# A change to a kernel

A Trainium2 kernel in raw Bass. Each change is traced through the code before it is run; then its result is given, and at the end why.

## The inputs

From the reference program:

~~~python
kernel_name = 'mk_decoder_postln_d2_seqx_r8_2ffb65'
~~~

The reference program's inputs, by name, type and shape:

~~~text
x: float32 [2, 256, 512]
ctx_4096: float32 [2, 512, 512]
mask_1x1xSxS2_ff0: float32 [1, 1, 256, 512]
L0_attn_wq: float32 [4096, 512]
L0_attn_wk: float32 [1024, 512]
L0_attn_wv: float32 [1024, 512]
L0_attn_wo: float32 [512, 4096]
L0_xattn_x1_scale: float32 [1]
L0_xattn_x1_zp: float32 [1]
L0_xattn_x2_scale: float32 [1]
L0_xattn_x2_zp: float32 [1]
L0_ffn_W_res: float32 [16, 512]
L0_ffn_W_pre: float32 [4, 512]
L0_ffn_W_post: float32 [4, 512]
L0_ffn_H_res_base: float32 [4, 4]
L0_ffn_H_pre_base: float32 [4]
L0_ffn_H_post_base: float32 [4]
L0_ffn_gate: float32 [1]
L0_ffn_W_branch: float32 [128, 128]
L1_attn_Wq: float32 [4096, 512]
L1_attn_Wk: float32 [1024, 512]
L1_attn_Wv: float32 [1024, 512]
L1_attn_Wo: float32 [512, 4096]
L1_attn_Wg: float32 [4096, 512]
L1_attn_Win: float32 [32, 512]
L1_attn_dt_bias: float32 [32]
L1_attn_A_log_bias: float32 [32]
L1_attn_gnorm_w: float32 [128]
L1_xattn_Wq: float32 [4096, 512]
L1_xattn_Wk: float32 [1024, 512]
L1_xattn_Wv: float32 [1024, 512]
L1_xattn_Wo: float32 [512, 4096]
L1_xattn_q_norm_w: float32 [128]
L1_xattn_k_norm_w: float32 [128]
L1_ffn_weight: float32 [512, 512]
L1_ffn_bias: float32 [512]
L1_ffn_lora_A: float32 [3, 16, 512]
L1_ffn_lora_B: float32 [3, 512, 16]
L1_ffn_lora_start_indices: int32 [4]
~~~

## The kernel

This version passes the check below. Parts that the changes do not touch are left out, as marked.

~~~python
from contextlib import ExitStack
import math
import concourse.bass as bass
from concourse import mybir
F32 = mybir.dt.float32
F32R = mybir.dt.float32r
BF16 = mybir.dt.bfloat16
I32 = mybir.dt.int32
ALU = mybir.AluOpType
ACT = mybir.ActivationFunctionType
AX = mybir.AxisListType
P = 128
B, L, D = 2, 256, 512
T = B * L
NT = T // P
KC = D // P
C = 512
CT = C // P
HD = 128
NG, GH = 8, 4
STEPS = GH * B
# ... lines 22 to 25 left out
SINK_BLOCK = 10
TAU = 0.1
STREAMS = 4
LORA, RANK = 3, 16
ROUND = 12582912.0
def decoder_kernel(nc, a, out):
    sems = {}
    with ExitStack() as ctx:
# ... lines 34 to 37 left out
        def over(name, shape, host, skip=0):
            return nc.alloc_sbuf_tensor_at(name, shape, F32R, offset=address[host] + skip)
        def sem(name):
            if name not in sems:
                sems[name] = ctx.enter_context(nc.semaphore(name))
            return sems[name]
        def due(value):
            return not isinstance(value, int) or value > 0
        x = sb("x", [P, NT, D])
        xT = sb("xT", [P, KC, T])
        wq = [sb(f"wq{i}", [P, KC, GH * HD]) for i in range(2)]
        wkv = [sb(f"wkv{i}", [P, KC, 2 * HD]) for i in range(2)]
        wo = [sb(f"wo{i}", [P, GH, D]) for i in range(2)]
        wg = [sb(f"wg{i}", [P, KC, GH * HD]) for i in range(2)]
# ... lines 52 to 54 left out
        attT = [sb(f"attT{i}", [P, GH, T]) for i in range(2)]
# ... lines 56 to 59 left out
        ident = sb("ident", [P, P])
# ... lines 61 to 70 left out
        half = sb("half", [P, NT])
        bank = [ctx.enter_context(nc.psum_tensor(f"bank{i}", [P, 512], F32)) for i in range(8)]
        q2 = sb("q2", [P, B * CT, D])
# ... lines 74 to 76 left out
        gate = sb("gate", [P, 4])
# ... lines 78 to 88 left out
        cols = sb("cols", [P, 10, NG * GH])
        gc = [sb(f"gc{i}", [P, 10, GH]) for i in range(2)]
        win = sb("win", [P, KC, NG * GH])
        hvec = sb("hvec", [NG * GH, 6])
        lower = sb("lower", [P, P])
        ones = sb("ones", [P, P])
        dvec = sb("dvec", [P, 4])
        yss = [sb(f"yss{i}", [P, 3, GH]) for i in range(2)]
        amask = sb("amask", [P, 2, C])
# ... lines 98 to 101 left out
        low = sb("low", [64, T])
# ... lines 103 to 105 left out
        sig = [sb(f"sig{i}", [P, GH * HD]) for i in range(2)]
        ysq = sb("ysq", [P, 2, GH * HD], BF16)
        def groups(engine, body, count=NG):
            for g in range(2):
                body(g, g)
            with engine.Fori(1, count // 2) as i:
                for p in range(2):
                    body(2 * i + p, p)
        def piped_groups(engine, body):
            for g in range(2):
                body(g, g, False)
            with engine.Fori(1, NG // 2 - 1) as i:
                for p in range(2):
                    body(2 * i + p, p, False)
            for g in range(NG - 2, NG):
                body(g, g % 2, g == NG - 1)
# ... lines 122 to 146 left out
        def product(eng, dst, lhs, rhs, start, stop):
            (a_high, a_low), (b_high, b_low) = lhs, rhs
            eng.matmul(dst, a_high, b_high, start=start, stop=False)
            eng.matmul(dst, a_low, b_high, start=False, stop=False)
            return eng.matmul(dst, a_high, b_low, start=False, stop=stop)
        def split(pool, high, low, t, ready):
            one = ones[:, 0:1].broadcast_to([P, t.shape[2]])
            for c in range(t.shape[1]):
                last = pool.tensor_tensor(high[:, c, :], t[:, c, :], one, ALU.mult)
            last.then_inc(sem("split"), 1)
            pool.wait_ge(sem("split"), ready - 1)
            for c in range(t.shape[1]):
                last = pool.tensor_tensor(low[:, c, :], t[:, c, :], high[:, c, :].bitcast(F32), ALU.subtract)
            last.then_inc(sem("split"), 1)
        def project_split(eng, dst, w, cols, rhs, done):
            for c in range(KC):
                last = product(eng, dst, (w[0][:, c, cols], w[1][:, c, cols]), (rhs[0][c][:, :], rhs[1][c][:, :]),
                               c == 0, c == KC - 1)
            last.then_inc(sem(done), 1)
        def out_split(eng, l, dst, t, heads, w):
            cols = slice(t * P, (t + 1) * P)
            for h in heads:
                last = product(eng, dst[:, :], (att_high[:, h, cols], att_low[:, h, cols]),
                               (w[0][:, h, :], w[1][:, h, :]), h == 0, h == GH - 1)
            if heads[-1] == GH - 1:
                last.then_inc(sem(f"{l}_out"), 1)
        def project(eng, dst, w, cols, rhs, done=None):
            for c in range(KC):
                last = eng.matmul(dst, w[:, c, cols], rhs[:, c, :], start=(c == 0), stop=(c == KC - 1))
            if done:
                last.then_inc(sem(done), 1)
        def out_mm(eng, l, p, dst, t, heads, cnt=None):
            for h in heads:
                last = eng.matmul(dst[:, :], attT[p][:, h, t * P:(t + 1) * P], wo[p][:, h, :],
                                  start=(h == 0), stop=(h == GH - 1))
            if heads[-1] == GH - 1:
                last.then_inc(sem(f"{l}_out"), 1)
# ... lines 184 to 189 left out
        def load_group(sp, l, g, p, extra=(), before=()):
            for name, per in before:
                sp.wait_ge(sem(name), per * (NG - 1 + g))
            for name, dst, src, used, per in (("wkv", wkv, a[f"{l}_wkv"], "kvdone", 1),
                                              ("wq", wq, a[f"{l}_wq"], "proj", 5), *extra,
                                              ("wo", wo, a[f"{l}_wo"], "out", 4)):
                if due(per * (g - 1)):
                    sp.wait_ge(sem(f"{l}_{used}"), per * (g - 1))
                sp.dma_start(dst[p][:, :, :], src[bass.ds(g, 1)].rearrange("a p c n -> (a p) c n"))\
                  .then_inc(sem(f"{l}_{name}{p}"), 16)
        att_high = over("att_high", [P, GH, T], "attT0")
        att_low = over("att_low", [P, GH, T], "attT1")
        wq_high = [over(f"wq_high{i}", [P, KC, GH * HD], f"wg{i}") for i in range(2)]
        wq_low = [over(f"wq_low{i}", [P, KC, GH * HD], f"wq{i}") for i in range(2)]
        wo_low = [over(f"wo_low{i}", [P, GH, D], f"wo{i}") for i in range(2)]
        l0_wo_high = over("l0_wo_high", [P, GH, D], "wg1")
        l0_wk = [over(f"l0_wk{i}", [P, KC, HD], f"kT{i}", T * 4) for i in range(2)]
        l0_xT = ([over(f"l0_xT_high{c}", [P, T], host, at) for c, (host, at) in
# ... lines 208 to 214 left out
        L0_SPLIT = 46
        def l0_tensor(pe):
# ... lines 217 to 219 left out
                pe.wait_ge(sem("split"), l0_wk_ready(n))
# ... lines 221 to 223 left out
            def value(n, p):
# ... lines 225 to 227 left out
                for t in range(NT):
                    for c in range(KC):
                        last = pe.matmul(bank[2][:, t * P:(t + 1) * P], xT[:, c, t * P:(t + 1) * P],
                                         wkv[p][:, c, HD:2 * HD], start=(c == 0), stop=(c == KC - 1))
# ... lines 232 to 238 stand in the diff
                    pe.wait_ge(sem("l0_unproj"), 5 * n + h)
                project_split(pe, bank[(h + 1) % 2][:, :], (wq_high[0], wq_low[p]),
                              slice(h * HD, (h + 1) * HD), l0_xT, "l0_proj")
            def body(g, p, last):
# ... lines 243 to 257 left out
                def turn_probs(s):
# ... lines 259 to 262 left out
                    src = prob[s % 2][:, 0, :]
                    for at in (0, P, 2 * P):
                        done = pe.transpose(dst[:, at:at + P], src[:, at:at + P], ident[:, :])
# ... lines 266 to 272 left out
                        pe.wait_ge(sem("att_low"), 8 * g + s - 1)
# ... lines 274 to 308 left out
                pe.wait_ge(sem("split"), l0_wo_ready(g, last))
                pe.wait_ge(sem("l0_scaled"), 8 * g + 8)
                pe.wait_ge(sem("att_low"), 8 * g + 6)
# ... lines 312 to 314 left out
                pe.wait_ge(sem("att_low"), 8 * g + 8)
                out_split(pe, "l0", bank[3], 0, [3], w)
                out_split(pe, "l0", bank[4], 1, [3], w)
# ... lines 318 to 324 stand in the diff
                query(0, 0, h)
            pe.wait_ge(sem("ld_const"), 6 * 16)
            piped_groups(nc.tensor, body)
        def l0_scalar(act):
            def value(n, p):
                act.wait_ge(sem("l0_kvdone"), n + 1)
# ... lines 331 to 334 left out
            def body(g, p, last):
                def exps(s):
# ... lines 337 to 339 left out
                    for n, (at, to) in enumerate(((0, P), (P, 3 * P))):
                        done = act.activation(prob[s % 2][:, 0, at:to], logit[s % 2][:, 0, at:to], ACT.Exp,
# ... lines 342 to 367 left out
                    act.wait_ge(sem("l0_out"), 4 * g)
# ... lines 369 to 383 left out
                pair(turned, 3)
# ... lines 385 to 394 stand in the diff
                rope_psum_copies(act, "l0", 0, h + 1, bank[(h + 1) % 2])
            piped_groups(nc.scalar, body)
        def l0_gpsimd(pool):
            def split_keys(n, p, ready):
                if due(8 * (n - p) + 16):
                    pool.wait_ge(sem(f"l0_wkv{p}"), 8 * (n - p) + 16)
                if due(5 * (n - 1) + 1):
                    pool.wait_ge(sem("l0_proj"), 5 * (n - 1) + 1)
                split(pool, l0_wk[0], l0_wk[1], wkv[p][:, :, 0:HD], ready)
            def body(g, p, last):
# ... lines 405 to 409 left out
                        pool.wait_ge(sem("l0_proj"), 5 * n)
# ... lines 411 to 414 left out
                    pool.wait_ge(sem("l0_out"), 4 * g)
# ... lines 416 to 431 left out
        def l0_vector(dve):
            def body(g, p, last):
# ... lines 434 to 452 left out
                def rest(s):
                    h, b = s // B, s % B
                    dve.wait_ge(sem("l0_headed"), 8 * g + s + 1)
                    at = (slice(None), h, slice(b * L, (b + 1) * L))
                    dve.tensor_tensor(att_low[at], bank[7 if s % 2 == 0 else 2][:, 0:L],
                                      att_high[at].bitcast(F32), ALU.subtract).then_inc(sem("att_low"), 1)
# ... lines 459 to 494 left out
                quantise(3)
# ... lines 496 to 508 stand in the diff
                rope_sum(dve, "l0", 0, h + 1, qT[0][:, h, :])
# ... lines 510 to 512 left out
            dve.tensor_scalar(gate[:, 1:2], gate[:, 0:1], -1.0, 80.0, ALU.mult, ALU.min).then_inc(sem("quant"), 1)
            piped_groups(nc.vector, body)
        TURN_BANKS = [5, 6, 7, 2]
        def ln_vector(dve, n, after=None):
# ... lines 517 to 531 left out
            pool.wait_ge(sem("half"), 1)
# ... lines 533 to 540 left out
        def ln_split(dve, n):
            for t in range(NT):
                dve.wait_ge(sem("ln_xT"), NT * n + t + 1)
# ... lines 544 to 550 stand in the diff
                dst = xT[:, :, t * P:(t + 1) * P] if high is None else high[:, :, t * P:(t + 1) * P]
                act.activation(dst,
                               bank[TURN_BANKS[t]][:, :].rearrange("p (c t) -> p c t", c=KC), ACT.Copy)\
                   .then_inc(sem("ln_xT"), 1)
        def fake_quant(eng, t, k, done, seen=0):
            s, z, r = quant[:, 2 * k:2 * k + 1], quant[:, 2 * k + 1:2 * k + 2], quant[:, 4 + k:5 + k]
            src, dst = t if isinstance(t, tuple) else (t, t)
# ... lines 558 to 564 left out
        def cross_vector(dve):
            q1 = attT[0]
            for t in range(NT):
                dve.wait_ge(sem("ln_xT"), t + 1)
                cols = slice(t * P, (t + 1) * P)
# ... lines 570 to 586 left out
                pe.wait_ge(sem("ln_xT"), NT * 1 + t + 1)
# ... lines 588 to 606 left out
        def step(dve, ins):
            tally[0] += 1
            ins.then_inc(sem("vector_step"), 1)
            dve.wait_ge(sem("vector_step"), tally[0])
# ... lines 611 to 712 left out
        def sink_rounds(eng, who, r0, n, h4=None, over_rows=None, over_cols=None):
# ... lines 714 to 766 left out
        def row(k):
            return qT[k // 4][0:NG * GH, k % 4, :]
# ... lines 769 to 771 left out
        def decay(b, blk):
# ... lines 773 to 792 stand in the diff
            act.activation(row(4), row(2), ACT.Ln).then_inc(sem("dt_scalar"), 1)
            act.wait_ge(sem("dt_vector"), 3)
            for b in range(B):
                last = act.activation(row(7)[:, b * L:b * L + P], row(6)[:, b * L:b * L + P], ACT.Exp, scale=-1.0,
# ... lines 797 to 809 stand in the diff
            dve.wait_ge(sem("dt_vector"), 2)
            step(dve, dve.scalar_tensor_tensor(row(3), row(2), -1.0, row(1), ALU.add, ALU.subtract))
            step(dve, dve.scalar_tensor_tensor(row(3), row(0), 0.0, row(3), ALU.max, ALU.subtract))
            dve.wait_ge(sem("dt_scalar"), 3)
# ... lines 814 to 820 left out
            dve.wait_ge(sem("dt_scalar"), 4)
            for b in range(B):
# ... lines 823 to 828 stand in the diff
                    sp.wait_ge(sem("l1_dexp"), 2 * (g - 1))
                src = a["g_rows"][bass.ds(GH * g, GH), b * L:(b + 1) * L]
                sp.dma_start(grow(b, p), src.unsqueeze(0).broadcast_to([P, GH, L])).then_inc(sem(f"l1_rows{b}{p}"), 16)
        def l1_tensor(pe):
            def body(g, p):
                turn = 8 * (g - p) + 16
# ... lines 835 to 841 stand in the diff
                    else:
# ... lines 843 to 850 stand in the diff
                        if due(6 * g + 3 * (b - 1) + n + 1):
# ... lines 852 to 855 left out
                def outputs(b):
                    pe.wait_ge(sem("l1_v"), g + 1)
                    for c in range(2):
                        n = 2 * b + c
                        pe.wait_ge(sem("l1_w"), 6 * g + 3 * b + (1 if c == 0 else 3))
                        if due(4 * g + n - 1):
                            pe.wait_ge(sem("l1_z"), 4 * g + n - 1)
                        for h in range(GH):
                            hs = slice(h * P, (h + 1) * P)
                            last = pe.matmul(bank[6 + c][:, hs], decay(b, c)[:, hs], v[p][:, 2 * b, :],
                                             start=True, stop=(c == 0))
                            if c:
                                last = pe.matmul(bank[6 + c][:, hs], decay(b, 2)[:, hs], v[p][:, 2 * b + 1, :],
                                                 start=False, stop=True)
# ... lines 870 to 900 stand in the diff
# ... lines 901 to 907 left out
# ... lines 908 to 927 stand in the diff
                        act.wait_ge(sem("l1_y"), 4 * (g - 1) + 2 * b + 2)
# ... lines 929 to 931 left out
                    act.activation(decay(b, 2), decay(b, 2), ACT.Exp).then_inc(sem("l1_dexp"), 1)
                def sigmoid(t):
                    s = sig[t % 2]
                    act.wait_ge(sem("l1_gclamp"), 4 * g + t + 1)
# ... lines 936 to 942 stand in the diff
                    act.activation(s[:, :], s[:, :], ACT.Exp, scale=-1.0).then_inc(sem("l1_sig"), 1)
                def squares(n):
                    act.wait_ge(sem("l1_y"), 4 * g + n + 1)
                    if due(4 * g + n - 1):
                        act.wait_ge(sem("l1_yrms"), 4 * g + n - 1)
                    for h in range(GH):
                        last = act.activation(ysq[:, n % 2, h * P:(h + 1) * P], bank[6 + n % 2][:, h * P:(h + 1) * P],
                                              ACT.Square, accum_out=yss[n % 2][:, 0, h:h + 1])
# ... lines 951 to 957 stand in the diff
                act.wait_ge(sem("l1_kvdone"), g + 1)
                if due(4 * (g - 1)):
                    act.wait_ge(sem("l1_y"), 4 * (g - 1))
                act.activation(v[p][:, 0:NT, :].rearrange("p a b -> p (a b)"), bank[2][:, :], ACT.Copy)\
                   .then_inc(sem("l1_v"), 1)
# ... lines 963 to 999 stand in the diff
                    dve.wait_ge(sem(f"l1_rows{b}{p}"), 8 * (g - p) + 16)
                    if due(4 * (g - 1) + 2 * b + 2):
                        dve.wait_ge(sem("l1_y"), 4 * (g - 1) + 2 * b + 2)
                    for c in range(2):
                        for h in range(GH):
                            last = dve.scalar_tensor_tensor(decay(b, 2 * c)[:, h * P:(h + 1) * P],
                                                            grow(b, p)[:, h, c * P:(c + 1) * P],
                                                            gc[p][:, 2 * b + c, h:h + 1], lower[:, :],
                                                            ALU.subtract, ALU.add)
# ... lines 1009 to 1017 stand in the diff
                    for n, col in enumerate((4 + 2 * b, 8 + b, 5 + 2 * b)):
# ... lines 1019 to 1025 left out
                def mean(n):
                    dve.wait_ge(sem("l1_ysq"), 4 * g + n + 1)
                    dve.tensor_scalar(yss[n % 2][:, 1, :], yss[n % 2][:, 0, :], 1.0 / HD, 1e-5,
                                      ALU.mult, ALU.add).then_inc(sem("l1_ymean"), 1)
# ... lines 1030 to 1041 stand in the diff
                dve.wait_ge(sem("l1_gc"), g + 1)
# ... lines 1043 to 1050 left out
                clamp(1)
# ... lines 1052 to 1066 stand in the diff
            dve.wait_ge(sem("rows_out"), 16)
            groups(nc.vector, body)
        KV_BANKS = [2, 7]
# ... lines 1070 to 1079 left out
                    sp.wait_ge(sem("kv_proj"), 4 * g + 4)
# ... lines 1081 to 1090 left out
        def kv_tensor(pe):
            def body(g, p):
                pe.wait_ge(sem(f"kv_w{p}"), 8 * (g - p) + 16)
                weights = kT[p][:, :].rearrange("p (c n) -> p c n", c=KC)
                for n in range(4):
                    if due(4 * g + n - 1):
                        pe.wait_ge(sem("kv_copied"), 4 * g + n - 1)
                    for i in range(2):
                        t = 2 * n + i
                        for c in range(KC):
                            last = pe.matmul(bank[KV_BANKS[n % 2]][:, i * 256:(i + 1) * 256],
                                             wg[t // CT][:, c, t % CT * P:(t % CT + 1) * P], weights[:, c, :],
                                             start=(c == 0), stop=(c == KC - 1))
                    last.then_inc(sem("kv_proj"), 1)
# ... lines 1105 to 1107 left out
        def kv_copy(act, unit):
            g, n = unit // 4, unit % 4
            p = g % 2
            act.wait_ge(sem("kv_proj"), unit + 1)
            if n == 0 and g >= 2:
                act.wait_ge(sem(f"kv_out{p}"), 32 * (g // 2))
            src = bank[KV_BANKS[n % 2]][:, :].rearrange("p (t c) -> p t c", t=2)
            for dst, at in ((logit, 0), (prob, HD)):
# ... lines 1116 to 1126 stand in the diff
        def x_load(sp, g, p, first=False):
            def source(name):
                return a[name][bass.ds(g, 1)]
            if first:
                sp.wait_ge(sem("l1_rope"), 5 * NG)
                sp.wait_ge(sem("l1_out"), 4 * (NG - 1 + g))
            if due(2 * (g - 1)):
                sp.wait_ge(sem("x_kturn"), 2 * (g - 1))
            for half_ in range(2):
                sp.dma_start(raw_keys(p, half_)[:, :],
                             source("kv_keys")[:, :, half_ * 512:(half_ + 1) * 512].rearrange("a p n -> (a p) n"))\
                  .then_inc(sem(f"x_keys{p}"), 16)
            if due(4 * (g - 1)):
                sp.wait_ge(sem("x_proj"), 4 * (g - 1))
            sp.dma_start(wq[p][:, :, :], source("x_wq").rearrange("a p c n -> (a p) c n"))\
              .then_inc(sem(f"x_wq{p}"), 16)
            if due(8 * (g - 1)):
                sp.wait_ge(sem("x_value"), 8 * (g - 1))
            sp.dma_start(flat(v[p]), source("kv_values").rearrange("a p n -> (a p) n")).then_inc(sem(f"x_values{p}"), 16)
            if due(4 * (g - 1)):
                sp.wait_ge(sem("x_out"), 4 * (g - 1))
            sp.dma_start(wo[p][:, :, :], source("x_wo").rearrange("a p c n -> (a p) c n"))\
              .then_inc(sem(f"x_wo{p}"), 16)
        def x_wo_ready(g, last_group=False):
            return X_SPLIT + 4 * g + (4 if last_group else 6)
        def x_wq_ready(n):
            return X_SPLIT + (2 if isinstance(n, int) and n == 0 else 4 * n)
        def x_tensor(pe):
            def query(n, p, h):
                if h == 0:
                    pe.wait_ge(sem("split"), x_wq_ready(n))
# ... lines 1158 to 1181 left out
            def body(g, p, last_group):
                n, turn = g + 1, 8 * (g - p) + 16
# ... lines 1184 to 1213 left out
                        pe.wait_ge(sem("att_low"), X_LOW + 8 * g + s - 1)
# ... lines 1215 to 1243 left out
                pe.wait_ge(sem("split"), x_wo_ready(g, last_group))
                pe.wait_ge(sem("x_scaled"), 16 * g + 16)
                pe.wait_ge(sem("att_low"), X_LOW + 8 * g + 6)
# ... lines 1247 to 1249 left out
                pe.wait_ge(sem("att_low"), X_LOW + 8 * g + 8)
# ... lines 1251 to 1341 left out
            pool.wait_ge(sem("l1_gate"), 4 * (NG - 1))
# ... lines 1343 to 1375 left out
            pool.wait_ge(sem("l1_gate"), 4 * NG)
# ... lines 1377 to 1426 left out
                                      ALU.subtract).then_inc(sem("att_low"), 1)
# ... lines 1428 to 1462 left out
                pe.wait_ge(sem("ln_xT"), NT * 5)
# ... lines 1464 to 1469 left out
                pe.wait_ge(sem("low"), 2)
# ... lines 1471 to 1485 left out
                                  sel[:, b:b + 1], None, ALU.mult).then_inc(sem("low"), 1)
# ... lines 1487 to 1492 left out
        def _(sp):
            sp.dma_start(ones[:, :], a["ones"]).then_inc(sem("ld_xT"), 16)
            sp.dma_start(xT[:, :, :], a["xT"]).then_inc(sem("ld_xT"), 16)
# ... lines 1496 to 1512 left out
            sp.wait_ge(sem("l0_score"), 8 * NG)
            sp.wait_ge(sem("l0_out"), 4 * NG)
            for b in range(B):
# ... lines 1516 to 1539 stand in the diff
            with nc.sync.Fori(1, NG // 2) as i:
                for p in range(2):
                    x_load(sp, 2 * i + p, p)
            sp.wait_ge(sem("x_proj"), 4 * (NG - 1))
            sp.dma_start(wq[0][:, :, :], a["ffn_w"]).then_inc(sem("ld_ffn"), 16)
            for dst, name in ((loraA[:, :, :], "loraA"), (loraB[:, :], "loraB"), (lim[:, :], "lim")):
                sp.dma_start(dst, a[name]).then_inc(sem("ld_ffn"), 16)
# ... lines 1547 to 1552 left out
        def _(act):
            act.preload_act_table_set("natural_log_exp_and_others")
            l0_scalar(act)
# ... lines 1556 to 1561 stand in the diff
            ln_scalar(act, 3, xT_high)
# ... lines 1563 to 1565 left out
        def _(pool):
            pool.memset(half[:, :], -0.5).then_inc(sem("half"), 1)
            l0_gpsimd(pool)
            ln_gpsimd(pool, 0)
# ... lines 1570 to 1575 stand in the diff
            ln_gpsimd(pool, 3)
            pool.memset(low[:, :], 1.0).then_inc(sem("low_ones"), 1)
# ... lines 1578 to 1581 left out
        def _(pe):
# ... lines 1583 to 1588 left out
            pe.wait_ge(sem("kv_copied"), 4 * NG)
            ln_tensor(pe, 2)
# ... lines 1591 to 1597 stand in the diff
        @block.vector
# ... lines 1599 to 1615 left out
def kernel(**inputs):
# ... lines 1617 to 1635 left out
    first = np.where(rows[:P, None] >= 107, key[None, :P], f32(1.0))
# ... lines 1637 to 1684 left out
    aps["g_rows"] = nc.dram_tensor("g_rows", (NG * GH, T), mb.dt.float32, kind="Internal").ap()
# ... lines 1686 to 1691 left out
~~~

## The check

Each version is built for the chip and then run in the instruction-level simulator with its race detector on. The run must end, and the outputs must be finite and agree with the reference within bounds. A version can fail by a data race, a semaphore race, a deadlock, NaN or inf, wrong values, a read of memory that it has not written, or a refusal by the build. The simulator fills memory that was never written with NaN and refuses most reads of bytes that still belong to an earlier tile. The race detector takes semaphore waits and drains, with what follows from them, as order. Queue order serves between TensorE's matmuls and transposes, except in the row-tile case below; on another engine it does not order a compute instruction's write after an earlier compute instruction's read, whatever the distance. It also counts as data races, when nothing orders them, two engines on one PSUM bank and 32-partition quadrant, reads included; two matmuls from different row tiles of one tiling mode into one bank and quadrant; and two Pool instructions in which different Q7 cores both read or both write the same 16 partitions, the cores being counted from each operand's start partition. A wait on an engine's compute instruction covers its earlier compute instructions. Most reads of SBUF or PSUM bytes last written under another tensor's name are refused, padding included.

## Change 1, to the kernel above

~~~diff
--- before.py
+++ after.py
@@ -232,7 +232,7 @@
                 last.then_inc(sem("l0_kvdone"), 1)
             def query(n, p, h):
                 if isinstance(n, int) and n == 0:
-                    pe.wait_ge(sem("xT_low"), 2 * KC)
+                    pe.wait_ge(sem("low_part"), 2 * KC)
                 else:
                     pe.wait_ge(sem("split"), 6 * n)
                 if due(5 * n + h):
@@ -318,7 +318,7 @@
                 pe.wait_ge(sem("l0_unproj"), 5 * (g + 2) if not last else 5 * NG)
                 out_split(pe, "l0", bank[1], 2, [0, 1, 2, 3], w)
                 out_split(pe, "l0", bank[0], 3, [0, 1, 2, 3], w)
-            pe.wait_ge(sem("xT_low"), KC)
+            pe.wait_ge(sem("low_part"), KC)
             key(0, 0)
             value(0, 0)
             for h in range(GH):
@@ -385,10 +385,10 @@
                 pair(headed, 3)
             act.wait_ge(sem("ld_xT"), 2 * 16)
             for c in range(KC):
-                act.activation(l0_xT[0][c][:, :], xT[:, c, :], ACT.Copy).then_inc(sem("first_high"), 1)
+                act.activation(l0_xT[0][c][:, :], xT[:, c, :], ACT.Copy).then_inc(sem("high_part"), 1)
             act.wait_ge(sem("l0_wq0"), 16)
             for c in range(KC):
-                act.activation(wq_high[0][:, c, :], wq[0][:, c, :], ACT.Copy).then_inc(sem("first_high"), 1)
+                act.activation(wq_high[0][:, c, :], wq[0][:, c, :], ACT.Copy).then_inc(sem("high_part"), 1)
             rope_psum_copies(act, "l0", 0, 0, bank[0])
             value(0, 0)
             for h in range(GH):
@@ -496,13 +496,13 @@
                 for t in range(NT):
                     residual_add(dve, "l0", g, t, bank[OUT_BANKS[t]])
             for c in range(KC):
-                dve.wait_ge(sem("first_high"), c + 1)
+                dve.wait_ge(sem("high_part"), c + 1)
                 dve.tensor_tensor(l0_xT[1][c][:, :], xT[:, c, :], l0_xT[0][c][:, :].bitcast(F32), ALU.subtract)\
-                   .then_inc(sem("xT_low"), 1)
+                   .then_inc(sem("low_part"), 1)
             for c in range(KC):
-                dve.wait_ge(sem("first_high"), KC + c + 1)
+                dve.wait_ge(sem("high_part"), KC + c + 1)
                 dve.tensor_tensor(wq_low[0][:, c, :], wq[0][:, c, :], wq_high[0][:, c, :].bitcast(F32),
-                                  ALU.subtract).then_inc(sem("xT_low"), 1)
+                                  ALU.subtract).then_inc(sem("low_part"), 1)
             dve.wait_ge(sem("ld_const"), 6 * 16)
             rope_sum(dve, "l0", 0, 0, kT[0][:, 0:T])
             for h in range(GH):
@@ -544,7 +544,7 @@
                 cols = slice(t * P, (t + 1) * P)
                 dve.tensor_tensor(xT_low[:, :, cols],
                                   bank[TURN_BANKS[t]][:, :].rearrange("p (c t) -> p c t", c=KC),
-                                  xT_high[:, :, cols].bitcast(F32), ALU.subtract).then_inc(sem("xT_low"), 1)
+                                  xT_high[:, :, cols].bitcast(F32), ALU.subtract).then_inc(sem("low_part"), 1)
         def ln_scalar(act, n, high=None):
             for t in range(NT):
                 act.wait_ge(sem("ln_turn"), NT * n + t + 1)
@@ -773,20 +773,53 @@
             flat = probT[b][:, :, :].rearrange("p a b -> p (a b)")
             return flat[:, blk * 512:(blk + 1) * 512] if blk < 2 else tmp[6 + b][:, :]
         L1_OUT = [1, 0, 3, 4]
+        xT_high = over("xT_high", [P, KC, T], "q2")
+        l1_xT = ([xT_high[:, c, :] for c in range(KC)],
+                 [over(f"l1_xT_low{c}", [P, T], host, T * 4)[:, :] for c, host in enumerate(("kT0", "kT1", "v0", "v1"))])
+        l1_wk = [over(f"l1_wk{i}", [P, KC, HD], "amask", i * C * 4) for i in range(2)]
+        l1_wq_high = over("l1_wq_high", [P, KC, GH * HD], "wq1")
+        l1_wg = [over(f"l1_wg_{part}", [P, KC, GH * HD], host) for part, host in (("high", "wg1"), ("low", "wg0"))]
+        l1_wo_high = over("l1_wo_high", [P, GH, D], "wo1")
+        L1_HIGH, L1_LOW, L1_ATT = 2 * KC, 2 * KC, STEPS * NG
+        def high_weights(act, high, t):
+            for c in range(KC):
+                last = act.activation(high[:, c, :], t[:, c, :], ACT.Copy)
+            last.then_inc(sem("high_part"), 1)
+        def low_weights(eng, done, high, low, t):
+            for c in range(KC):
+                last = eng.tensor_tensor(low[:, c, :], t[:, c, :], high[:, c, :].bitcast(F32), ALU.subtract)
+            last.then_inc(sem(done), 1)
+        def l1_wo_high_at(g):
+            return L1_HIGH + 2 + KC + 3 * g + 1
+        def l1_high_first(act):
+            act.wait_ge(sem("l1_wq0"), 16)
+            high_weights(act, l1_wq_high, wq[0])
+            act.wait_ge(sem("l1_wg0"), 16)
+            high_weights(act, l1_wg[0], wg[0])
+        def l1_split_keys(pool, n, p):
+            if due(8 * (n - p) + 16):
+                pool.wait_ge(sem(f"l1_wkv{p}"), 8 * (n - p) + 16)
+            if due(5 * (n - 1) + 1):
+                pool.wait_ge(sem("l1_proj"), 5 * (n - 1) + 1)
+            split(pool, l1_wk[0], l1_wk[1], wkv[p][:, :, 0:HD], L0_SPLIT + 4 * n + 2)
         def dt_tensor(pe):
             pe.wait_ge(sem("ld_l1"), 16 * 4)
             pe.wait_ge(sem("ln_xT"), NT * 3)
             for c in range(KC):
-                last = pe.matmul(bank[0][0:NG * GH, :], win[:, c, :], xT[:, c, :], start=(c == 0), stop=(c == KC - 1))
+                last = pe.matmul(bank[7][0:NG * GH, :], win[:, c, :], xT[:, c, :], start=(c == 0), stop=(c == KC - 1))
             last.then_inc(sem("dt"), 1)
+        def dt_turn(pe):
             pe.wait_ge(sem("dt_vector"), 4)
             for n in range(10):
                 src, at = ((row(6), n * P), (row(5), (n - 4) * P), (row(7), (n - 8) * L))[(n >= 4) + (n >= 8)]
-                last = pe.transpose(bank[1][:, n * 32:(n + 1) * 32], src[:, at:at + P], ident[0:32, 0:32])
+                last = pe.transpose(bank[5][:, n * 32:(n + 1) * 32], src[:, at:at + P], ident[0:32, 0:32])
             last.then_inc(sem("dt_turn"), 1)
         def dt_scalar(act):
             act.wait_ge(sem("ld_l1"), 16 * 4)
             act.activation(hvec[:, 2:3], hvec[:, 1:2], ACT.Exp).then_inc(sem("dt_scalar"), 1)
+            act.wait_ge(sem("ln_xT"), NT * 3)
+            for c in range(KC):
+                act.activation(xT_high[:, c, :], xT[:, c, :], ACT.Copy).then_inc(sem("high_part"), 1)
             act.wait_ge(sem("dt_vector"), 1)
             act.activation(row(1), row(1), ACT.Exp).then_inc(sem("dt_scalar"), 1)
             act.wait_ge(sem("dt_vector"), 2)
@@ -797,13 +830,17 @@
                                       bias=row(6)[:, b * L + P - 1:b * L + P])
             last.then_inc(sem("dt_scalar"), 1)
             act.wait_ge(sem("dt_turn"), 1)
-            act.activation(cols[:, :, :].rearrange("p a b -> p (a b)"), bank[1][:, 0:320], ACT.Copy)\
+            act.activation(cols[:, :, :].rearrange("p a b -> p (a b)"), bank[5][:, 0:320], ACT.Copy)\
                .then_inc(sem("dt_scalar"), 1)
         def dt_vector(dve):
             dve.wait_ge(sem("dt_scalar"), 1)
             step(dve, dve.tensor_scalar(hvec[:, 3:4], hvec[:, 2:3], -1.0, None, ALU.mult))
+            for c in range(KC):
+                dve.wait_ge(sem("high_part"), L1_HIGH + 2 + c + 1)
+                dve.tensor_tensor(l1_xT[1][c], xT[:, c, :], l1_xT[0][c].bitcast(F32), ALU.subtract)\
+                   .then_inc(sem("low_part"), 1)
             dve.wait_ge(sem("dt"), 1)
-            step(dve, dve.tensor_scalar(row(0), bank[0][0:NG * GH, :], hvec[:, 0:1], None, ALU.add))
+            step(dve, dve.tensor_scalar(row(0), bank[7][0:NG * GH, :], hvec[:, 0:1], None, ALU.add))
             dve.scalar_tensor_tensor(row(1), row(0), -1.0, row(0), ALU.mult, ALU.min).then_inc(sem("dt_vector"), 1)
             dve.wait_ge(sem("dt_scalar"), 2)
             dve.tensor_scalar(row(2), row(1), 1.0, None, ALU.add).then_inc(sem("dt_vector"), 1)
@@ -823,6 +860,30 @@
                 last = dve.tensor_tensor(row(7)[:, b * L:b * L + P], row(7)[:, b * L:b * L + P],
                                          row(5)[:, b * L:b * L + P], ALU.mult)
             last.then_inc(sem("dt_vector"), 1)
+        def weights_of(name, g):
+            return a[name][bass.ds(g, 1)].rearrange("a p c n -> (a p) c n")
+        def l1_load_keys(sp, g, p):
+            if due(g - 1):
+                sp.wait_ge(sem("l1_kvdone"), g - 1)
+            sp.dma_start(wkv[p][:, :, :], weights_of("l1_wkv", g)).then_inc(sem(f"l1_wkv{p}"), 16)
+        def l1_load_queries(sp, g):
+            if due(5 * g):
+                sp.wait_ge(sem("l1_proj"), 5 * g)
+            sp.dma_start(wq[0][:, :, :], weights_of("l1_wq", g)).then_inc(sem("l1_wq0"), 16)
+        def l1_load_gates(sp, g):
+            if due(4 * g):
+                sp.wait_ge(sem("l1_gate"), 4 * g)
+            sp.dma_start(wg[0][:, :, :], weights_of("l1_wg", g)).then_inc(sem("l1_wg0"), 16)
+        def l1_load_outputs(sp, g):
+            if due(4 * g):
+                sp.wait_ge(sem("l1_out"), 4 * g)
+            sp.dma_start(wo[0][:, :, :], weights_of("l1_wo", g)).then_inc(sem("l1_wo0"), 16)
+        def l1_load_ahead(sp, g, p):
+            l1_load_keys(sp, g, p)
+            l1_load_rows(sp, g, p)
+            l1_load_queries(sp, g)
+            l1_load_gates(sp, g)
+            l1_load_outputs(sp, g)
         def l1_load_rows(sp, g, p):
             for b in range(B):
                 if due(2 * (g - 1)):
@@ -835,7 +896,8 @@
                 def q(h, waits):
                     if due(waits):
                         pe.wait_ge(sem("l1_unproj"), waits)
-                    project(pe, bank[(h + 1) % 2][:, :], wq[p], slice(h * HD, (h + 1) * HD), xT, "l1_proj")
+                    project_split(pe, bank[(h + 1) % 2][:, :], (l1_wq_high, wq_low[0]),
+                                  slice(h * HD, (h + 1) * HD), l1_xT, "l1_proj")
                 def gates(t):
                     if t < 2:
                         pe.wait_ge(sem("l1_unproj"), 5 * g + 4 + t)
@@ -843,8 +905,9 @@
                         if due(4 * g + t - 1):
                             pe.wait_ge(sem("l1_gclamp"), 4 * g + t - 1)
                     for c in range(KC):
-                        last = pe.matmul(bank[(t + 1) % 2][:, :], xT[:, c, t * P:(t + 1) * P], wg[p][:, c, :],
-                                         start=(c == 0), stop=(c == KC - 1))
+                        last = product(pe, bank[(t + 1) % 2][:, :],
+                                       [part[c][:, t * P:(t + 1) * P] for part in l1_xT],
+                                       [part[:, c, :] for part in l1_wg], c == 0, c == KC - 1)
                     last.then_inc(sem("l1_gate"), 1)
                 def scores(b):
                     for n, (kt, qt) in enumerate(((0, 0), (0, 1), (1, 1))):
@@ -870,31 +933,33 @@
                         last.then_inc(sem("l1_y"), 1)
                 def turn_z(n):
                     pe.wait_ge(sem("l1_z"), 4 * g + n + 1)
-                    pe.wait_ge(sem("l1_headed"), 4 * g + n)
+                    pe.wait_ge(sem("att_low"), L1_ATT + 4 * g + n)
                     for h in range(GH):
                         last = pe.transpose(bank[2][:, h * P:(h + 1) * P],
-                                            q2[:, 4 * p + n, h * P:(h + 1) * P], ident[:, :])
+                                            q2[:, KC + n, h * P:(h + 1) * P], ident[:, :])
                     last.then_inc(sem("l1_zturn"), 1)
                 def out_tile(t):
-                    pe.wait_ge(sem("l1_headed"), 4 * g + t + 1)
-                    out_mm(pe, "l1", p, bank[L1_OUT[t]], t, [0, 1, 2, 3])
-                pe.wait_ge(sem(f"l1_wkv{p}"), turn)
+                    pe.wait_ge(sem("att_low"), L1_ATT + 4 * g + t + 1)
+                    out_split(pe, "l1", bank[L1_OUT[t]], t, [0, 1, 2, 3], (l1_wo_high, wo_low[0]))
+                pe.wait_ge(sem("split"), L0_SPLIT + 4 * g + 2)
                 if due(4 * (g - 1) + 2):
                     pe.wait_ge(sem("l1_added"), 4 * (g - 1) + 2)
-                project(pe, bank[0][:, :], wkv[p], slice(0, HD), xT, "l1_proj")
-                if due(4 * g):
-                    pe.wait_ge(sem("l1_headed"), 4 * g)
+                project_split(pe, bank[0][:, :], l1_wk, slice(0, HD), l1_xT, "l1_proj")
+                pe.wait_ge(sem(f"l1_wkv{p}"), turn)
+                pe.wait_ge(sem("att_low"), L1_ATT + 4 * g)
                 for t in range(NT):
                     for c in range(KC):
                         last = pe.matmul(bank[2][:, t * P:(t + 1) * P], xT[:, c, t * P:(t + 1) * P],
                                          wkv[p][:, c, HD:2 * HD], start=(c == 0), stop=(c == KC - 1))
                 last.then_inc(sem("l1_kvdone"), 1)
-                pe.wait_ge(sem(f"l1_wq{p}"), turn)
+                pe.wait_ge(sem("split"), L0_SPLIT + 4 * g + 3)
                 q(0, 0)
+                if isinstance(g, int) and g == 0:
+                    dt_turn(pe)
                 q(1, 5 * g + 1)
                 q(2, 5 * g + 2)
                 q(3, 5 * g + 3)
-                pe.wait_ge(sem(f"l1_wg{p}"), turn)
+                pe.wait_ge(sem("split"), L0_SPLIT + 4 * g + 4)
                 gates(0)
                 gates(1)
                 pe.wait_ge(sem("l1_rope"), 5 * g + 5)
@@ -908,20 +973,20 @@
                 pe.wait_ge(sem("l1_v"), g + 1)
                 turn_z(0)
                 turn_z(1)
-                pe.wait_ge(sem(f"l1_wo{p}"), turn)
+                outputs(1)
+                pe.wait_ge(sem("low_part"), L1_LOW + KC + g + 1)
                 pe.wait_ge(sem("l1_gclamp"), 4 * g + 4)
                 out_tile(0)
-                outputs(1)
                 out_tile(1)
                 turn_z(2)
                 turn_z(3)
                 pe.wait_ge(sem("l1_w"), 6 * g + 6)
                 out_tile(2)
                 out_tile(3)
-            pe.wait_ge(sem("dt_scalar"), 5)
+            pe.wait_ge(sem("low_part"), L1_LOW + KC)
             groups(nc.tensor, body)
         def l1_scalar(act):
-            def body(g, p):
+            def body(g, p, last_group):
                 def decays(b):
                     act.wait_ge(sem(f"l1_rows{b}{p}"), 8 * (g - p) + 16)
                     if due(4 * (g - 1) + 2 * b + 2):
@@ -936,7 +1001,7 @@
                     if due(4 * g + t - 1):
                         act.wait_ge(sem("l1_sil"), 4 * g + t - 1)
                     at = 3 * (4 * g + t)
-                    act.activation(s[:, :], q2[:, 4 * p + t, :], ACT.Exp, scale=-1.0).then_inc(sem("l1_sig"), 1)
+                    act.activation(s[:, :], q2[:, KC + t, :], ACT.Exp, scale=-1.0).then_inc(sem("l1_sig"), 1)
                     act.wait_ge(sem("l1_sig"), at + 1)
                     act.activation(s[:, :], s[:, :], ACT.Ln, bias=ones[:, 0:1]).then_inc(sem("l1_sig"), 1)
                     act.wait_ge(sem("l1_sig"), at + 2)
@@ -951,7 +1016,9 @@
                     last.then_inc(sem("l1_ysq"), 1)
                 def headed(n):
                     act.wait_ge(sem("l1_zturn"), 4 * g + n + 1)
-                    act.activation(attT[p][:, :, n * P:(n + 1) * P],
+                    if due(4 * g):
+                        act.wait_ge(sem("l1_out"), 4 * g)
+                    act.activation(att_high[:, :, n * P:(n + 1) * P],
                                    bank[2][:, :].rearrange("p (h t) -> p h t", h=GH), ACT.Copy,
                                    scale=dvec[:, 0:1]).then_inc(sem("l1_headed"), 1)
                 rope_psum_copies(act, "l1", g, 0, bank[0])
@@ -963,37 +1030,62 @@
                 for j in range(4):
                     rope_psum_copies(act, "l1", g, j + 1, bank[(j + 1) % 2])
                 decays(0)
+                act.wait_ge(sem("l1_wo0"), 16 * (g + 1))
+                high_weights(act, l1_wo_high, wo[0])
                 sigmoid(0)
                 sigmoid(1)
                 decays(1)
+                if not last_group:
+                    act.wait_ge(sem("l1_wq0"), 16 * (g + 2))
+                    high_weights(act, l1_wq_high, wq[0])
                 sigmoid(2)
                 sigmoid(3)
                 squares(0)
                 squares(1)
-                if due(4 * (g - 1)):
-                    act.wait_ge(sem("l1_out"), 4 * (g - 1))
                 headed(0)
                 headed(1)
+                if not last_group:
+                    act.wait_ge(sem("l1_wg0"), 16 * (g + 2))
+                    high_weights(act, l1_wg[0], wg[0])
                 squares(2)
                 squares(3)
                 headed(2)
                 headed(3)
-            groups(nc.scalar, body)
+            piped_groups(nc.scalar, body)
+        def l1_gpsimd_first(pool):
+            l1_split_keys(pool, 0, 0)
+            pool.wait_ge(sem("high_part"), L1_HIGH + 1)
+            low_weights(pool, "split", l1_wq_high, wq_low[0], wq[0])
         def l1_gpsimd(pool):
-            def body(g, p):
+            def body(g, p, last_group):
+                n = g + 1
+                def gated(t):
+                    pool.wait_ge(sem("l1_sig"), 3 * (4 * g + t + 1))
+                    pool.tensor_tensor(q2[:, KC + t, :], q2[:, KC + t, :], sig[t % 2][:, :],
+                                       ALU.mult).then_inc(sem("l1_sil"), 1)
                 for j in range(5):
                     rope_sin_part(pool, "l1", g, j)
+                if not last_group:
+                    l1_split_keys(pool, n, 1 - p)
+                gated(0)
+                gated(1)
+                if not last_group:
+                    pool.wait_ge(sem("high_part"), l1_wo_high_at(g) + 1)
+                    low_weights(pool, "split", l1_wq_high, wq_low[0], wq[0])
+                gated(2)
+                gated(3)
                 for t in range(NT):
-                    pool.wait_ge(sem("l1_sig"), 3 * (4 * g + t + 1))
-                    pool.tensor_tensor(q2[:, 4 * p + t, :], q2[:, 4 * p + t, :], sig[t % 2][:, :],
-                                       ALU.mult).then_inc(sem("l1_sil"), 1)
-                for n in range(NT):
-                    pool.wait_ge(sem("l1_ymean"), 4 * g + n + 1)
-                    if due(4 * g + n - 1):
-                        pool.wait_ge(sem("l1_z"), 4 * g + n - 1)
-                    pool.tensor_tensor(yss[n % 2][:, 2, :], yss[n % 2][:, 1, :], half[:, :], ALU.pow)\
+                    pool.wait_ge(sem("l1_ymean"), 4 * g + t + 1)
+                    if due(4 * g + t - 1):
+                        pool.wait_ge(sem("l1_z"), 4 * g + t - 1)
+                    pool.tensor_tensor(yss[t % 2][:, 2, :], yss[t % 2][:, 1, :], half[:, :], ALU.pow)\
                         .then_inc(sem("l1_yrms"), 1)
-            groups(nc.gpsimd, body)
+                if not last_group:
+                    pool.wait_ge(sem("high_part"), l1_wo_high_at(g) + 2)
+                    low_weights(pool, "split", l1_wg[0], l1_wg[1], wg[0])
+            pool.wait_ge(sem("high_part"), L1_HIGH + 2)
+            low_weights(pool, "split", l1_wg[0], l1_wg[1], wg[0])
+            piped_groups(nc.gpsimd, body)
         def l1_vector(dve):
             def body(g, p):
                 def exponents(b):
@@ -1009,9 +1101,9 @@
                     last.then_inc(sem("l1_dsub"), 1)
                 def clamp(t):
                     dve.wait_ge(sem("l1_gate"), 4 * g + t + 1)
-                    if due(4 * (g - 1) + t - 3):
-                        dve.wait_ge(sem("l1_zturn"), 4 * (g - 1) + t - 3)
-                    dve.tensor_scalar(q2[:, 4 * p + t, :], bank[(t + 1) % 2][:, :], -44.0, None, ALU.max)\
+                    if due(4 * (g - 1) + t + 1):
+                        dve.wait_ge(sem("l1_zturn"), 4 * (g - 1) + t + 1)
+                    dve.tensor_scalar(q2[:, KC + t, :], bank[(t + 1) % 2][:, :], -44.0, None, ALU.max)\
                        .then_inc(sem("l1_gclamp"), 1)
                 def weights(b):
                     dve.wait_ge(sem("l1_dexp"), 2 * g + b + 1)
@@ -1030,12 +1122,18 @@
                 def gated(n):
                     dve.wait_ge(sem("l1_yrms"), 4 * g + n + 1)
                     dve.wait_ge(sem("l1_sil"), 4 * g + n + 1)
-                    z = q2[:, 4 * p + n, :]
+                    z = q2[:, KC + n, :]
                     for h in range(GH):
                         hs = slice(h * P, (h + 1) * P)
                         last = dve.scalar_tensor_tensor(z[:, hs], bank[6 + n % 2][:, hs],
                                                         yss[n % 2][:, 2, h:h + 1], z[:, hs], ALU.mult, ALU.mult)
                     last.then_inc(sem("l1_z"), 1)
+                def rest(n):
+                    dve.wait_ge(sem("l1_headed"), 4 * g + n + 1)
+                    at = (slice(None), slice(None), slice(n * P, (n + 1) * P))
+                    dve.scalar_tensor_tensor(att_low[at], bank[2][:, :].rearrange("p (h t) -> p h t", h=GH),
+                                             dvec[:, 0:1], att_high[at].bitcast(F32), ALU.mult, ALU.subtract)\
+                       .then_inc(sem("att_low"), 1)
                 if due(6 * (g - 1)):
                     dve.wait_ge(sem("l1_w"), 6 * (g - 1))
                 dve.tensor_copy(gc[p][:, :, :], cols[:, :, bass.ds(GH * g, GH)]).then_inc(sem("l1_gc"), 1)
@@ -1052,15 +1150,21 @@
                 weights(0)
                 clamp(2)
                 clamp(3)
+                dve.wait_ge(sem("high_part"), l1_wo_high_at(g))
+                low_weights(dve, "low_part", l1_wo_high, wo_low[0], wo[0])
                 mean(0)
                 mean(1)
                 gated(0)
                 gated(1)
                 weights(1)
+                rest(0)
+                rest(1)
                 mean(2)
                 mean(3)
                 gated(2)
                 gated(3)
+                rest(2)
+                rest(3)
                 for t in range(NT):
                     residual_add(dve, "l1", g, t, bank[L1_OUT[t]])
             dve.wait_ge(sem("dt_scalar"), 5)
@@ -1116,11 +1220,10 @@
                 last = act.activation(flat(dst[p])[:, n * 256:(n + 1) * 256].rearrange("p (t c) -> p t c", t=2),
                                       src[:, :, at:at + HD], ACT.Copy)
             last.then_inc(sem("kv_copied"), 1)
-        xT_high = over("xT_high", [P, KC, T], "q2")
         xT_low = over("xT_low", [P, KC, T], "xT")
         x_xT = [[t[:, c, :] for c in range(KC)] for t in (xT_high, xT_low)]
-        X_SPLIT = L0_SPLIT
-        X_LOW = 8 * NG
+        X_SPLIT = L0_SPLIT + 4 * NG
+        X_LOW = (STEPS + NT) * NG
         wo_high = over("wo_high", [P, GH, D], "q2", KC * T * 4)
         def raw_keys(p, half_):
             return tmp[4 * p + half_]
@@ -1516,24 +1619,24 @@
                 sp.dma_start(wg[b][:, :, :], a["ctxT"][b]).then_inc(sem(f"ld_ctxT{b}"), 16)
             for g in range(2):
                 kv_weights_load(sp, g, g)
-            for g in range(2):
-                load_group(sp, "l1", g, g, (), (("l0_kvdone", 1), ("l0_proj", 5), ("l0_out", 4)))
+            for name, per in (("l0_kvdone", 1), ("l0_proj", 5)):
+                sp.wait_ge(sem(name), per * NG)
+            l1_load_keys(sp, 0, 0)
+            l1_load_queries(sp, 0)
+            l1_load_outputs(sp, 0)
             kv_sync(sp)
-            gate_load = (("wg", wg, a["l1_wg"], "gate", 4),)
-            for g in range(2):
-                sp.wait_ge(sem("kv_proj"), 4 * NG)
-                sp.dma_start(wg[g][:, :, :], a["l1_wg"][g]).then_inc(sem(f"l1_wg{g}"), 16)
-            for g in range(2):
-                sp.wait_ge(sem(f"kv_out{g}"), 32 * NG // 2)
+            sp.wait_ge(sem("kv_proj"), 4 * NG)
+            l1_load_gates(sp, 0)
+            for p in range(2):
+                sp.wait_ge(sem(f"kv_out{p}"), 32 * NG // 2)
             sp.wait_ge(sem("dt_vector"), 3)
             sp.dma_start(a["g_rows"], row(6)).then_inc(sem("rows_out"), 16)
             sp.wait_ge(sem("rows_out"), 16)
-            for g in range(2):
-                l1_load_rows(sp, g, g)
+            l1_load_rows(sp, 0, 0)
+            l1_load_ahead(sp, 1, 1)
             with nc.sync.Fori(1, NG // 2) as i:
                 for p in range(2):
-                    load_group(sp, "l1", 2 * i + p, p, gate_load)
-                    l1_load_rows(sp, 2 * i + p, p)
+                    l1_load_ahead(sp, 2 * i + p, p)
             for g in range(2):
                 x_load(sp, g, g, True)
             sp.dma_start(amask[:, :, :], a["amask"]).then_inc(sem("ld_mask"), 16)
@@ -1556,6 +1659,7 @@
             ln_scalar(act, 0)
             mix_scalar(act)
             sink_scalar(act)
+            l1_high_first(act)
             ln_scalar(act, 2)
             dt_scalar(act)
             l1_scalar(act)
@@ -1570,6 +1674,7 @@
             ln_gpsimd(pool, 1)
             mix_gpsimd(pool)
             sink_gpsimd(pool)
+            l1_gpsimd_first(pool)
             ln_gpsimd(pool, 2)
             l1_gpsimd(pool)
             x_gpsimd_first(pool)
@@ -1591,7 +1696,7 @@
             dt_tensor(pe)
             l1_tensor(pe)
             ln_tensor(pe, 3)
-            pe.wait_ge(sem("xT_low"), 2 * KC + NT)
+            pe.wait_ge(sem("low_part"), L1_LOW + KC + NG + NT)
             x_tensor(pe)
             ln_tensor(pe, 4)
             ffn_tensor(pe)
~~~

### Trace

1. Inventory of the diff, in order.
- `xT_low` becomes semaphore `low_part`, and `first_high` becomes `high_part`.
- New l1 overlays: `xT_high` on q2; `l1_xT_low` on the upper parts of kT0, kT1, v0 and v1; `l1_wk` on amask; `l1_wq_high` on wq1; `l1_wg` on wg1 and wg0; `l1_wo_high` on wo1.
- dt matmuls move to bank 7, and dt transposes to bank 5 inside group 0.
- New one-slot loaders use `wq[0]`, `wg[0]` and `wo[0]`.
- l1 PE key, query, gate and `out_tile` products become three-term. `turn_z`, `out_tile` and the value matmul now wait on `att_low`, and `outputs(1)` moves up.
- ACT writes high parts and `att_high`. Pool and DVE write low parts, and DVE adds `rest`.
- Gate tiles move to `q2[:, KC + n]`.
- `X_SPLIT`, `X_LOW` and the `low_part` wait before `x_tensor` are rebased. SP's l1 load order is rewritten; `x_load` is untouched.

2. `high_part` count. Layer 0 gives 2*KC = 8, `l1_high_first` gives 2 (10), and `dt_scalar` gives 4 (14). Each group then adds wo, wq and wg. `l1_wo_high_at(g)` = 8+2+4+3g+1 = 15+3g: group 0 at 15, 16, 17; group 3 at 24, 25, 26; group 7 at 36, where only wo follows. DVE's xT waits are 11 to 14, matching `L1_HIGH + 2 + c + 1`.

3. `low_part` count. Layer 0 gives 8, the dt splits bring it to 12, eight groups bring it to 20, and `ln_split` brings it to 24. After layer 0 the PE waits are 12, 12+g+1 and 8+4+8+4 = 24. All agree.

4. `split` count. Base 46. Keys of group 0 give 47 and 48 (inner wait 47), wq 49, wg 50. Group 1 gives 51 to 54. Group 7 ends at 78, which is `X_SPLIT` = 46+32. PE waits 48, 49 and 50 for g=0, and 76, 77 and 78 for g=7. For `att_low`, layer 0 gives 64 and l1 gives 4 per group, so 96 = (8+4)*8 = `X_LOW`. These close.

5. Does group 0 deadlock around `dt_turn`? ACT waits for `dt_turn` before its rope copies. PE first needs only `split` 48 and 49 and `att_low` 64, then runs key, value and `q(0)` with no unproj wait. Pool's wq part needs `high_part` 9, issued before `dt_scalar`. `dt_turn` needs `dt_vector` 4, whose DVE work does not depend on l1. No cycle appears.

6. Mid-group cycle, g=3. ACT waits `l1_wq0` ≥ 80, issued once `l1_proj` ≥ 20. PE posts q(3) of group 3 before its gates, so this is met. ACT waits `l1_wg0` ≥ 80 after `l1_gate` ≥ 16; gates(3) needs clamps, which need only the previous group's zturn up to 12 in all plus gate 16. PE's `outputs(1)` needs `weights(1)`, and that needs `decays(1)`, which comes before ACT's wq wait. `turn_z(2)` needs `att_low` 64+14, which `rest(1)` posts after `headed(1)`. It closes.

7. Bank 2: ACT `headed(n)` reads, DVE `rest(n)` reads after `l1_headed`, and PE's next transpose or value write waits on `att_low`. Both readers are thereby finished. `att_high` is rewritten after `l1_out` ≥ 4g, and that covers both halves' PE reads.

8. Is q2 shared badly? `xT_high` takes 4*512*4 = 8192 bytes, which is q2 rows 0 to 3. Gate tiles use rows 4 to 7. Disjoint. The dve clamp waits for the same tile's previous transpose: for t=0, `4*(g-1)+1`.

9. One-slot weights inside l1. `l1_load_outputs(sp, g)` waits `l1_out` ≥ 4g, so group g's wo DMA follows every `out_split` of group g-1 that reads `wo_low[0]` (bytes of wo0). `l1_load_queries` waits 5g and `l1_load_gates` waits 4g. Group 7's wo DMA follows `l1_out` ≥ 28. Inside the layer the slots are protected.

10. The handover to layer 3 is the next question: what protects `wo[0]` when `x_load(sp, 0, 0, True)` runs? Its waits are `l1_rope` ≥ 5*NG = 40 and `l1_out` ≥ 4*(NG-1+0) = 28. For g=0 `due(2*(g-1))`, `due(4*(g-1))` and `due(8*(g-1))` are all false, so nothing more is awaited before `sp.dma_start(wo[p][:, :, :], source("x_wo")...)` with p=0. With two slots, 28 sufficed: slot 0's last user was group 6. Now group 7 also uses `wo[0]`.

11. Follow group 7. SP issues its l1_wo load at `l1_out` ≥ 28, then reaches `x_load(0)`. That needs `l1_rope` 40, which DVE's rope sums post in the early part of group 7. After them in DVE order come `clamp(2)`, `clamp(3)`, the wait for `high_part` 36 and `low_weights(dve, "low_part", l1_wo_high, wo_low[0], wo[0])`. PE reads `wo_low[0]` in `out_tile(0..3)` still later, ending at `l1_out` 32. The x_wo DMA into wo0 is ordered after none of those. The two DMAs into `wo[0]`, l1_wo(7) and x_wo(0), also have no completion wait between them on SP. The Trainium skill's DMA page ("Two DMAs through the same engine are not ordered") states that the same queue does not order them; only the completion semaphore does.

12. Could a later wait on SP cover it? Only `x_load(1)` waits `l1_out` ≥ 32, and that comes after `x_load(0)` has issued everything. Hence a write/read and write/write race on wo0 holds on every schedule.

13. The same place for v0. `l1_xT_low2` lies on v0 from byte 2048. The x values DMA writes all of `flat(v[0])`, while group 7's `gates(2)` and `gates(3)` read `l1_xT[1][2]` with no `l1_gate` wait in `x_load`. The declaration of v is left out; if it spans eight 128-column tiles, this is a second race, issued just before the wo one. `wq[0]` is covered: `l1_rope` 40 implies `l1_proj` 40.

14. amask is reloaded after `x_load(1)`'s `l1_out` ≥ 32, so `l1_wk` is no longer read. The new Pool operands are SBUF only, and DVE's `rest` takes one PSUM tensor input; both are legal.

15. Forecast: counters, banks and progress hold through l1. The first expected failure is at its end, where `x_load(0)` overwrites v0 and wo0 under waits made for two slots while group 7 still reads them. The wo0 conflict is certain from printed lines, and a race detector should report it before any wrong value is compared.

Verdict before the run: it fails with a data race (chance of passing: 4 in 100).

### Result

The version failed with a data race.

~~~text
RaceCondition: Single-core race (core 0)
WRITE(v0) without proper synchronization with prior op READ(l1_xT_low2_71) which is PE instruction #3544, but this WRITE is only synchronized with PE instructions through #3536. The current op is SDMA packets on HWDGE queue of SP (qSPDynamicHW) engines 0,1,2,3,4,5,6,7,8,9,10,11,12,13,14,15 (#122 on engine 0).
Prior Instruction I-7363 :  PE Matmult out=[dt.float32@bank1_set:[[512, 128], [1, 512]]] in=[dt.float32r@l1_wg_high_76_set+1024:[[2048, 128], [1, 512]], dt.float32r@l1_xT_low2_71_set:[[512, 128], [1, 128]]] start_tensor_calc=False stop_tensor_calc=False tile_size=(128, 128) tile_position=(0, 0) 
Current Instruction I-329 :  SP DMACopy out=[dt.float32@v0_set:[[1024, 128], [1, 1024]]] in=[dt.float32@kv_values_set:[[1024, 128], [1, 1024]]] queue=qSPDynamicHW mode=Copy oob_is_err=True cce_op=AluOpType.bypass single_packet=False ant_dge_precooked=True  update:S[x_values0]+=16
~~~

## Trying a fix

Step 13 named this race: I-329's write of `v0`, ordered through PE #3536, against PE #3544 reading `l1_xT_low2_71`; steps 10 to 12 add `wo[0]`. The repair supplies `l1_out` 32 before slot 0 reloads, and gate count 32 where Pool still waits 28, likely for `wg0`.

~~~diff
--- before.py
+++ after.py
@@ -1233,5 +1233,5 @@
             if first:
                 sp.wait_ge(sem("l1_rope"), 5 * NG)
-                sp.wait_ge(sem("l1_out"), 4 * (NG - 1 + g))
+                sp.wait_ge(sem("l1_out"), 4 * NG)
             if due(2 * (g - 1)):
                 sp.wait_ge(sem("x_kturn"), 2 * (g - 1))
@@ -1443,5 +1443,5 @@
             piped_groups(nc.scalar, body)
         def x_gpsimd_first(pool):
-            pool.wait_ge(sem("l1_gate"), 4 * (NG - 1))
+            pool.wait_ge(sem("l1_gate"), 4 * NG)
             pool.wait_ge(sem("x_wq0"), 16)
             split(pool, wq_high[0], wq_low[0], wq[0], x_wq_ready(0))
~~~

The last `out_tile` of group 7 posts `l1_out` 32 after PE's gate matmuls and all reads of `wo_low[0]`, so both x DMAs follow them. Every l1 load is issued earlier on SP, and no gate needs later Pool work, so neither wait should deadlock. The remaining risk is a hidden conflict in left-out layer 3 lines whose waits assume the former slots. Chance of passing: 77 in 100.

The patched version passed the check.

The run confirms that the detector's fault is gone and that no deadlock or later race shows; the patched version was not run on a chip. The patch cures the fault but adds more order than needed: slot 0's key, query and value loads no longer overlap group 7's output products, though the values need only the gate count. The Pool hunk adds no order, and `wg0` was not exposed: `gated(3)` of group 7, earlier on Pool, already waits for `l1_sig` 96, which comes after `clamp(3)` and so after `l1_gate` 32. No run tested the SP hunk alone.

## Why change 1 failed

The deciding rule is the check's: a write must be ordered after the earlier read of its bytes. The Trainium skill's architecture overview calls unsynced concurrent access to one memory a real hazard, so a chip could feed x values into the gates (not run). Before the change v0 held no low part of xT, and the slot's last l1 user was group 6, which the old output count covered.

The trace in hindsight. The forecast was right. Step 10 decided it by asking what the unchanged `x_load` waits protect, and step 13 found the reported pair of buffers. Step 13 names only "`gates(2)` and `gates(3)`", yet the exposure starts earlier: the reported read fits `gates(0)`, since `l1_rope` 40 covers PE only through `q(3)`. The same step left the size of v open; the message settles it at 1024 floats per partition. The wo0 conflict of steps 11 and 12 was not reported, since the v0 DMA is issued first; the printed waits bear it out, and the patched version closes it with the same wait on `l1_out` 4*NG. Step 11 places the rope sums by left-out lines. The semaphore totals of steps 2 to 4 hold. Step 5 says that PE first needs "only" `split` 48 and 49 and `att_low` 64, but the diff also makes it wait for `low_part` 12 before group 0 and for `l1_wkv0` 16 before the value matmuls. ACT's four `high_part` increments for that `low_part` come before its `dt_turn` wait, and `split` 48 already follows `l1_wkv0` 16, so these waits add no cycle. Step 6 has the clamps that `gates(3)` of group 3 needs reach gate 16, which `gates(3)` itself posts; it waits only for `l1_gclamp` 14, and the two clamps behind that need gate 14 and zturn 10.

To carry over. When a change cuts two weight slots to one or lays a long-lived tensor on a buffer's spare half, recheck the next phase's first writes into those bytes: waits sized for the old last user may no longer cover the new last reader.
